# A change to a kernel

A Trainium2 kernel in raw Bass. Each change is traced through the code before it is run; then its result is given, and at the end why.

## The inputs

The reference program's inputs, by name, type and shape:

~~~text
x: float32 [32, 128, 512]
ctx_2048: float32 [32, 128, 512]
L0_attn_Wq: float32 [512, 512]
L0_attn_Wk: float32 [512, 512]
L0_attn_Wv: float32 [512, 512]
L0_attn_Wo: float32 [512, 512]
L0_xattn_gamma: float32 []
L0_ffn_w1: float32 [2048, 512]
L0_ffn_b1: float32 [2048]
L0_ffn_ln_g: float32 [2048]
L0_ffn_ln_b: float32 [2048]
L0_ffn_w2: float32 [512, 2048]
L0_ffn_b2: float32 [512]
~~~

## The kernel

This version passes the check below. Parts that the changes do not touch are left out, as marked.

~~~python
from contextlib import ExitStack
import concourse.bass as bass
import numpy as np
from concourse import mybir
F32 = mybir.dt.float32
F32R = mybir.dt.float32r
BF16 = mybir.dt.bfloat16
ALU = mybir.AluOpType
ACT = mybir.ActivationFunctionType
AX = mybir.AxisListType
P = 128
S = 128
D = 512
KC = D // P
NH = 16
DH = D // NH
HPC = P // DH
XH = 8
XD = S // XH
F = 2048
# ... lines 21 to 23 left out
PARTS = 2
# ... lines 25 to 28 left out
HALF = P // 2
# ... lines 30 to 32 left out
def later(b):
    return not (isinstance(b, int) and b == 0)
def pipeline(eng, NB, depth, step, also=None):
    for t in range(depth + 1):
        step(t, lambda k: k <= t)
        if also:
            also(t)
    with eng.Fori(depth + 1, NB) as t:
        step(t, lambda k: True)
    for t in range(NB, NB + depth):
        step(t, lambda k: t - k < NB)
def self_attention(nc, NB, t_in, scratch):
    with ExitStack() as ctx:
        def sb(name, shape, dt=F32):
            return ctx.enter_context(nc.sbuf_tensor("a_" + name, shape, dt))
        def sem(name):
            return ctx.enter_context(nc.semaphore("a_" + name))
        stage = [sb(f"stage{n}", [P, KC, D]) for n in range(4)]
        w_hi = sb("w_hi", [P, KC, 3 * D], F32R)
        w_lo = sb("w_lo", [P, KC, 3 * D], F32R)
        wo_hi = sb("wo_hi", [P, KC, D], F32R)
        wo_lo = sb("wo_lo", [P, KC, D], F32R)
        ident = sb("ident", [P, P])
        ident_b = sb("ident_b", [P, P], BF16)
        mask4 = sb("mask4", [P, HPC, P], BF16)
        cos = sb("cos", [P, DH])
        sin = sb("sin", [P, DH])
        xT = sb("xT", [P, D])
        xT_hi = sb("xT_hi", [P, KC, P], F32R)
        xT_lo = sb("xT_lo", [P, KC, P], F32R)
        x = sb("x", [P, D])
        q_raw = sb("q_raw", [P, D])
        q_sin = sb("q_sin", [P, D])
        q_rot = sb("q_rot", [P, D])
# ... lines 67 to 80 stand in the diff
        bn = sb("bn", [P, 6])
        mv = sb("mv", [P, 2])
        vare = sb("vare", [P, 1])
        neg_half = sb("neg_half", [P, 1])
        rstd = sb("rstd", [P, 1])
        x1 = sb("x1", [P, D])
        x1_part = sb("x1_part", [P, PARTS, D], F32R)
# ... lines 88 to 94 stand in the diff
        w_lo_done = sem("w_lo_done")
        pool_const = sem("pool_const")
        xT_ld = sem("xT_ld")
        x_ld = sem("x_ld")
        c_ld = sem("c_ld")
        x1_st = sem("x1_st")
        part_st = sem("part_st")
# ... lines 102 to 124 stand in the diff
        out_done = sem("out_done")
        sum_done = sem("sum_done")
        stat_done = sem("stat_done")
        rstd_done = sem("rstd_done")
        x1_done = sem("x1_done")
        x1_split = sem("x1_split")
        c_split = sem("c_split")
        pool_passed = sem("pool_passed")
        dve_passed = sem("dve_passed")
        CONSTS = 4 + HPC
        block = ctx.enter_context(nc.Block())
        @block.sync
        def _(sp):
            def load_weight(n, w):
                sp.dma_start(stage[n][:, :, :], t_in[w]).then_inc(w_ld[n], 16)
            def step(t, on):
# ... lines 141 to 149 left out
                if on(2):
                    b = t - 2
                    if later(b):
                        sp.wait_ge(sum_done, b)
                    sp.dma_start(x[:, :], rows(t_in["x"], b)).then_inc(x_ld, 16)
                    sp.wait_ge(c_split, 2 * b + 2)
                    for j in range(PARTS):
                        dst = scratch["c_part"][bass.ds(b * PARTS * P + j * P, P), :]
                        sp.dma_start(dst.rearrange("(d h) q -> h d q", h=XH), c_part[:, j, :].bitcast(F32)).then_inc(
                            cpart_st, 16)
                if on(3):
# ... lines 161 to 186 stand in the diff
            sp.wait_ge(cpart_st, 16 * PARTS * NB)
        @block.gpsimd
        def _(pool):
            pool.memset(neg_half[:, :], -0.5).then_inc(pool_const, 1)
            def copy(out, in_):
                pool.sem_inc(pool_passed, 1)
                return pool.tensor_scalar(out, in_, 1.0, 0.0, ALU.mult, ALU.add)
# ... lines 194 to 200 stand in the diff
                                   xT_hi[:, :, :].bitcast(F32), ALU.subtract).then_inc(xT_split, 1)
# ... lines 202 to 208 stand in the diff
                for e in range(2):
                    pool.tensor_tensor(s3[:, :, e:DH:2], q3[:, :, 1 - e:DH:2],
                                       sin[:, e:DH:2].unsqueeze(1).broadcast_to([P, NH, DH // 2]),
                                       ALU.mult).then_inc(q_rope, 1)
                pool.tensor_tensor(r3, q3, cos[:, :].unsqueeze(1).broadcast_to([P, NH, DH]),
                                   ALU.mult).then_inc(q_rope, 1)
                pool.wait_ge(q_rope, 4 * b + 3)
                pool.tensor_tensor(q_rot[:, :], q_rot[:, :], q_sin[:, :], ALU.add).then_inc(q_rope, 1)
            def split2(src, part, s, b):
                copy(part[:, 0, :], src).then_inc(s, 1)
                pool.wait_ge(s, 2 * b + 1)
                pool.tensor_tensor(part[:, 1, :], src, part[:, 0, :].bitcast(F32), ALU.subtract).then_inc(s, 1)
            def power(b):
                pool.wait_ge(stat_done, 3 * b + 3)
                if later(b):
                    pool.wait_ge(x1_done, b)
                pool.tensor_tensor(rstd[:, :], vare[:, :], neg_half[:, :], ALU.pow).then_inc(rstd_done, 1)
            def split_x1(b):
                pool.wait_ge(x1_done, b + 1)
                if later(b):
                    pool.wait_ge(part_st, 16 * PARTS * b)
                split2(x1[:, :], x1_part, x1_split, b)
            def split_ctx(b):
                pool.wait_ge(c_ld, 16 * b + 16)
                if later(b):
# ... lines 234 to 330 stand in the diff
                for e in range(2):
                    dve.tensor_tensor(s3[:, :, e:DH:2], k3[:, :, 1 - e:DH:2],
                                      sin[:, e:DH:2].unsqueeze(1).broadcast_to([P, NH, DH // 2]),
# ... lines 334 to 362 stand in the diff
                dve.wait_ge(stat_done, 3 * b + 1)
                dve.sem_inc(dve_passed, 1)
                dve.bn_aggr(mv[:, :], bn[:, :]).then_inc(stat_done, 1)
                dve.wait_ge(stat_done, 3 * b + 2)
                dve.tensor_scalar(vare[:, :], mv[:, 1:2], EPS, None, ALU.add).then_inc(stat_done, 1)
            def norm_x1(b):
                dve.wait_ge(rstd_done, b + 1)
                if later(b):
                    dve.wait_ge(x1_st, 16 * b)
# ... lines 372 to 419 stand in the diff
            pipeline(dve, NB, 2, step)
        @block.tensor
        def _(pe):
            def triple(out, a_hi, a_lo, b_hi, b_lo):
                n = 0
                for a, b in ((a_hi, b_hi), (a_hi, b_lo), (a_lo, b_hi)):
                    for c in range(KC):
                        last = pe.matmul(out, a[:, c, :], b[:, c, :], start=(n == 0), stop=(n == 3 * KC - 1))
# ... lines 428 to 533 stand in the diff
    UNITS = XH * KC
    STEPS = XH
    def half(e, n=ROWS):
        return slice(HALF * e, HALF * e + n)
    def bank_of(k):
        return k % 3
    with ExitStack() as ctx:
        def sb(name, shape, dt=F32):
            return ctx.enter_context(nc.sbuf_tensor("b_" + name, shape, dt))
        def sem(name):
            return ctx.enter_context(nc.semaphore("b_" + name))
        xs = [[sb(f"xs{p}{g}", [P, 2, D], F32R) for g in range(2)] for p in range(2)]
        cs = [[sb(f"cs{p}{g}", [P, 2, D], F32R) for g in range(2)] for p in range(2)]
        ident = sb("ident", [P, P])
        cT_in = sb("cT_in", [P, KC, S])
        vT = [sb(f"vT{p}", [P, KC, XH, 2 * XD]) for p in range(2)]
        prob = [sb(f"prob{i}", [P, D]) for i in range(8)]
        smax = [sb(f"smax{g}", [P, 2, 2, KC]) for g in range(2)]
        neg_max = [sb(f"neg_max{g}", [XG * KC, P]) for g in range(2)]
        max_part = [sb(f"max_part{g}", [XG * KC, PARTS, P], F32R) for g in range(2)]
        heads = [sb(f"heads{g}", [P, D]) for g in range(2)]
        den = sb("den", [P, XH * D // P])
        rcp = sb("rcp", [P, XH * D // P])
        gamma = sb("gamma", [P, 1])
        rden = sb("rden", [P, XH * D // P])
# ... lines 559 to 566 left out
        score_done = sem("score_done")
        exp_done = sem("exp_done")
        max_score = sem("max_score")
        max_done = sem("max_done")
# ... lines 571 to 574 left out
        av_done = sem("av_done")
# ... lines 576 to 578 left out
        rden_done = sem("rden_done")
# ... lines 580 to 590 left out
        def pairs(eng, pair):
            pair(0, True, False)
            if NB > 4:
                with eng.Fori(1, NB // 2 - 1) as s:
# ... lines 595 to 597 left out
        def _(sp):
            def load_stacks(s, p, g):
                b = 2 * s + p
                def part_rows(src, e, part, n):
                    rows_of = src[bass.ds(b * (PARTS * P) + part * P, n * P), :].rearrange(
                        "(r h) q -> r h q", h=XH)
                    return rows_of[:, XG * g + 2 * e:XG * g + 2 * e + 2, :]
                for e in range(2):
                    for band, part, n in X_BANDS:
                        at = HALF * e + XD * band
                        sp.dma_start(xs[p][g][at:at + n * XD, :, :].bitcast(F32),
                                     part_rows(scratch["x_part"], e, part, n)).then_inc(stack_ld[p][g], 16)
                    for band, part, n in C_BANDS:
                        at = HALF * e + XD * band
                        sp.dma_start(cs[p][g][at:at + n * XD, :, :].bitcast(F32),
# ... lines 613 to 619 left out
            def load_den(b):
                for g in range(2):
                    sp.wait_ge(heads_st[g], 16 * b + 16)
                    src = scratch["heads"][bass.ds(b * (2 * P) + g * P, P), :].rearrange(
                        "(h r) q -> h r q", r=2 * XD)[:, XD, :]
                    sp.dma_start(den[64 * g:64 * (g + 1), :], src).then_inc(den_ld, 16)
            def store_rden(b):
                sp.wait_ge(rden_done, 2 * b + 3)
                sp.dma_start(scratch["rden"][bass.ds(b * P, P), :], rden[:, :]).then_inc(rden_st, 16)
            sp.wait_ge(ones_done, 2)
            load_stacks(0, 0, 0)
            sp.dma_start(ident[:, :], t_in["ident"]).then_inc(const_ld, 16)
# ... lines 632 to 638 left out
            def load_weights(m, c):
                cols = slice(c * F, (c + 1) * F)
                sp.dma_start(ffn_stage[m][:, cols], t_in[("w1T", "w2T")[m]][:, cols]).then_inc(ffn_ld[m], 16)
            def step(s, p, first, last, load, weights=((), ())):
# ... lines 643 to 649 left out
                if load:
                    sp.wait_ge(score_done, PAIRS * t + PAIRS // 2)
# ... lines 652 to 657 left out
                if load:
                    sp.wait_ge(score_done, PAIRS * t + PAIRS)
# ... lines 660 to 678 left out
        def _(pool):
# ... lines 680 to 689 left out
            def values(s, p, first=False):
                b = 2 * s + p
                pool.wait_ge(cT_ld, 16 * b + 16)
                if not first:
                    pool.wait_ge(av_done, STEPS * (b - 1))
                pool.sem_inc(pool_passed, 1)
                pool.tensor_scalar(vT[p][:, :, :, 0:XD], cT_in[:, :, :].rearrange("p c (h d) -> p c h d", h=XH),
                                   1.0, 0.0, ALU.mult, ALU.add).then_inc(vT_done, 1)
            def store_max(s, p, g, first=False):
                at = 4 * (2 * s + p) + 2 * g
# ... lines 700 to 704 left out
                pool.tensor_scalar(max_part[g][:, 0, :], neg_max[g][:, :], 1.0, 0.0, ALU.mult, ALU.add).then_inc(
                    part_done, 1)
                pool.wait_ge(part_done, at + 1)
                pool.tensor_tensor(max_part[g][:, 1, :], neg_max[g][:, :], max_part[g][:, 0, :].bitcast(F32),
                                   ALU.subtract).then_inc(part_done, 1)
                pool.wait_ge(part_done, at + 2)
# ... lines 711 to 716 left out
            values(0, 0, first=True)
            store_max(0, 0, 0, first=True)
            def step(s, p, first, last):
                store_max(s, p, 1, first=first)
                if not last:
                    values(*after(s, p), first=first)
# ... lines 723 to 728 left out
        def _(act):
            def copy_heads(b, g, first=False):
                act.wait_ge(av_done, STEPS * b + KC * (g + 1))
                if not first:
                    act.wait_ge(heads_st[g], 16 * b)
                act.activation(heads[g][:, :], av_ps[:, :], ACT.Copy).then_inc(heads_done, 1)
            def evict_max(b, g, first=False):
# ... lines 736 to 738 left out
                act.activation(neg_max[g][:, :], m_ps[0][0:XG * KC, 0, 0:P], ACT.Copy).then_inc(neg_done, 1)
            def step(t, first, second=False, last=False):
                for n in range(STEPS):
                    for j in range(XG):
                        k = XG * n + j
                        if j % 2 == 0:
                            act.wait_ge(score_done, PAIRS * t + k // 2 + 1)
                        if j == 0 and not (first and n < 2):
                            act.wait_ge(av_done, STEPS * t + n - 1)
                        act.activation(prob[k % 8][:, :], e_ps[bank_of(k)][:, :], ACT.Exp, scale=0.25).then_inc(
                            exp_done, 1)
# ... lines 750 to 764 left out
        def _(dve):
            def pair_max(b, u):
# ... lines 767 to 769 left out
                dve.tensor_reduce(smax[g][:, :, j, qc], m_ps[u % 2][:, :, :], AX.X, ALU.max,
                                  negate=True).then_inc(max_done, 1)
            def reciprocals(b, first=False):
                dve.wait_ge(den_ld, 32 * b + 32)
                dve.reciprocal(rcp[:, :], den[:, :]).then_inc(rden_done, 1)
                dve.wait_ge(rden_done, 2 * b + 2)
                if not first:
                    dve.wait_ge(rden_st, 16 * b)
                dve.tensor_scalar(rden[:, :], rcp[:, :], gamma[:, 0:1], None, ALU.mult).then_inc(rden_done, 1)
            dve.memset(rcp[:, :], 0.0).then_inc(rden_done, 1)
            dve.wait_ge(rden_done, 1)
# ... lines 781 to 783 left out
            def step(s, p, first, second, last):
                t = 2 * s + p
                for n in range(STEPS):
# ... lines 787 to 791 left out
                    if last and n in (0, STEPS - 1):
                        m = min(n, 1)
                        dve.wait_ge(ffn_ld[m], 16 * KC)
                        for c in range(KC):
                            dve.tensor_reduce(ffn_abs[:, m, c:c + 1], ffn_stage[m][:, c * F:(c + 1) * F], AX.X,
                                              ALU.add, apply_absolute_value=True).then_inc(ffn_sums, 1)
# ... lines 798 to 804 left out
        def _(pe):
            def max_unit(s, p, u, first=False, after_mt=None):
# ... lines 807 to 811 left out
                if not (first and u < 2):
                    pe.wait_ge(max_done, PAIRS * b + u - 1)
# ... lines 814 to 819 left out
            def transpose_max(s, p, g, beside):
                pe.wait_ge(max_done, beside)
                pe.transpose(m_ps[0][0:XG * KC, 0, 0:P], smax[g][:, :, :, :].rearrange("p e b c -> p (e b c)"),
                             ident[:, :]).then_inc(mt_done, 1)
            def products(s, p, n, first=False):
                b = 2 * s + p
                g, lc = divmod(n, KC)
                pe.wait_ge(exp_done, UNITS * b + XG * n + XG)
# ... lines 828 to 831 left out
                for h in range(XG):
                    e, j = divmod(h, 2)
                    last = pe.matmul(av_ps[2 * XD * h:2 * XD * (h + 1), :], vT[p][:, lc, XG * g + h, :],
                                     prob[(XG * n + 2 * j + e) % 8][:, :], start=(lc == 0), stop=(lc == KC - 1))
                last.then_inc(av_done, 1)
            def score_unit(s, p, u, first):
# ... lines 838 to 842 left out
                if u >= 1:
                    pe.wait_ge(exp_done, UNITS * t + 2 * u - 1)
                elif not first:
                    pe.wait_ge(exp_done, UNITS * t)
# ... lines 847 to 849 left out
                last.then_inc(score_done, 1)
# ... lines 851 to 878 left out
def feed_forward(nc, NB, t_in, scratch, stage, w_abs, out):
    N1 = F // D
    B1_ROWS = 3
    LAG = 4
    with ExitStack() as ctx:
        def sb(name, shape, dt=F32):
            return ctx.enter_context(nc.sbuf_tensor("c_" + name, shape, dt))
        def sem(name):
            return ctx.enter_context(nc.semaphore("c_" + name))
# ... lines 888 to 893 left out
        ident = sb("ident", [P, P])
        ident_b = sb("ident_b", [P, P], BF16)
# ... lines 896 to 904 left out
        rden = sb("rden", [P, D])
# ... lines 906 to 1025 left out
        def _(sp):
            for c, d in ((ones[:, :], t_in["ones"]), (ident_b[:, :], t_in["ident_b"]), (ident[:, :], t_in["ident"])):
                sp.dma_start(c, d).then_inc(const_ld, 16)
            sp.dma_start(b1_in[:, :], t_in["b1"].unsqueeze(0)).then_inc(b1_ld, 16)
# ... lines 1030 to 1036 left out
            def step(t, on):
                if on(0):
                    if later(t):
                        sp.wait_ge(x2_sum_done, t)
                    src = scratch["heads"][bass.ds(t * (2 * P), 2 * P), :].rearrange(
                        "(h r) q -> h r q", r=2 * XD)[:, 0:XD, :]
                    sp.dma_start(head[:, :], src).then_inc(up_ld, 16)
                    src = scratch["rden"][bass.ds(t * XH, XH), :].unsqueeze(1).broadcast_to([XH, XD, D])
                    sp.dma_start(rden[:, :], src).then_inc(up_ld, 16)
# ... lines 1046 to 1058 left out
            pipeline(sp, NB, 8, step, also=vectors)
# ... lines 1060 to 1062 left out
        def _(pool):
# ... lines 1064 to 1067 left out
            pool.tensor_scalar(b1_rows[0:1, :], b1_in[:, :], 1.0, 0.0, ALU.mult, ALU.add).then_inc(b1_split, 1)
            pool.wait_ge(b1_split, 1)
            pool.tensor_tensor(b1_lo[:, :], b1_in[:, :], b1_rows[0:1, :].bitcast(F32), ALU.subtract).then_inc(b1_split, 1)
            def unshift(m, c):
                dst = (w1 if m == 0 else w2)[:, :, :].rearrange("p a b -> p (a b)")
                pool.wait_ge(w_clipped, KC * m + c + 1)
                pool.tensor_scalar(dst[:, c * F:(c + 1) * F], stage[m][:, c * F:(c + 1) * F], 1.0, -ROUND,
                                   ALU.mult, ALU.add).then_inc(w_done, 1)
            def x2_var(b):
                pool.wait_ge(up_stat, 2 * b + 2)
                pool.sem_inc(pool_passed, 1)
                pool.tensor_scalar(up_var[:, :], up_mv[:, 1:2], 1.0, EPS, ALU.mult, ALU.add).then_inc(up_var_done, 1)
# ... lines 1080 to 1084 left out
            def x2_ratio(b):
                pool.wait_ge(up_rstd_done, b + 1)
                pool.sem_inc(pool_passed, 1)
                pool.tensor_scalar(up_ratio[:, :], up_mv[:, 1:2], up_rstd[:, 0:1], up_rstd[:, 0:1], ALU.mult,
                                   ALU.mult).then_inc(up_ratio_done, 1)
            def x2_mean_square(b):
                pool.wait_ge(up_ratio_done, b + 1)
                pool.sem_inc(pool_passed, 1)
                pool.tensor_scalar(up_ms[:, :], up_ratio[:, :], 1.0, EPS, ALU.mult, ALU.add).then_inc(up_ms_done, 1)
# ... lines 1094 to 1098 left out
            def scale_heads(b):
# ... lines 1100 to 1102 left out
                pool.tensor_tensor(x2_head[:, :], head[:, :], rden[:, :], ALU.mult).then_inc(heads_scaled, 1)
            def mid_variance(b):
                pool.wait_ge(mid_ss_done, b + 1)
                pool.sem_inc(pool_passed, 1)
                pool.tensor_scalar(mid_var[:, :], mid_ss[:, :], 1.0 / F, EPS, ALU.mult, ALU.add).then_inc(
# ... lines 1108 to 1113 left out
            def undo_scale(b):
                pool.wait_ge(up_scales, 4 * b + 4)
                pool.sem_inc(pool_passed, 1)
                pool.tensor_scalar(up_undq[:, :], up_inv[:, :], w_scale[:, 0:1], 127.0, ALU.mult, ALU.mult).then_inc(
# ... lines 1118 to 1122 left out
                pool.tensor_scalar(up_undq_part[:, 0:2], up_undq[:, 0:1].broadcast_to([P, 2]), 1.0, 0.0, ALU.mult,
                                   ALU.add).then_inc(undq_done, 1)
                pool.wait_ge(undq_done, 3 * b + 2)
                pool.tensor_tensor(up_undq_part[:, 2:3], up_undq[:, :], up_undq_part[:, 0:1].bitcast(F32),
                                   ALU.subtract).then_inc(undq_done, 1)
            def take_scale(b, new=True):
# ... lines 1129 to 1133 left out
                pool.tensor_scalar(up_dq_move[:, 0:LAG - 1], up_dq[:, 0:LAG - 1], 1.0, 0.0, ALU.mult, ALU.add).then_inc(
# ... lines 1135 to 1210 left out
        def _(act):
            act.wait_ge(pool_const, 3)
            def scale(m, c):
# ... lines 1214 to 1216 left out
                act.activation(part, part, ACT.Identity, bias=magic[:, 0:1],
                               scale=w_scale[:, m:m + 1]).then_inc(w_scaled, 1)
            def h_square(b):
# ... lines 1220 to 1222 left out
                act.activation(square[:, :], h_act[:, :], ACT.Square, bias=mid_neg[:, 0:1],
                               accum_out=mid_ss[:, 0:1]).then_inc(mid_ss_done, 1)
# ... lines 1225 to 1238 left out
            def silu(b):
# ... lines 1240 to 1244 left out
                act.activation(h_act[:, :], h_ps[:, :, :].rearrange("p n d -> p (n d)"), ACT.Silu,
                               scale=up_dq[:, LAG - 1:LAG]).then_inc(silu_done, 1)
# ... lines 1247 to 1256 left out
            def round_h(b):
                act.wait_ge(dn_scales, 3 * b + 3)
                act.activation(h_ln[:, :], h_ln[:, :], ACT.Identity, bias=magic[:, 0:1],
                               scale=dn_q[:, 0:1]).then_inc(rounded, 1)
# ... lines 1261 to 1459 left out
        def _(pe):
# ... lines 1461 to 1464 left out
            def transpose_h(b, g):
# ... lines 1466 to 1468 left out
                for c in range(8):
                    at = (8 * g + c) * P
# ... lines 1471 to 1514 left out
def decoder_layer(nc, NB, t_in, out):
# ... lines 1516 to 1522 left out
    rden = dram("scratch_rden", [NB * XH, D])
# ... lines 1524 to 1545 left out
def kernel(**inputs):
# ... lines 1547 to 1550 left out
    NB = x.shape[0]
# ... lines 1552 to 1574 left out
~~~

## The check

Each version is built for the chip and then run in the instruction-level simulator with its race detector on. The run must end, and the outputs must be finite and agree with the reference within bounds. A version can fail by a data race, a semaphore race, a deadlock, NaN or inf, wrong values, a read of memory that it has not written, or a refusal by the build. The simulator fills memory that was never written with NaN and refuses most reads of bytes that still belong to an earlier tile. The race detector takes semaphore waits and drains, with what follows from them, as order. Queue order serves between TensorE's matmuls and transposes, except in the row-tile case below; on another engine it does not order a compute instruction's write after an earlier compute instruction's read, whatever the distance. It also counts as data races, when nothing orders them, two engines on one PSUM bank and 32-partition quadrant, reads included; two matmuls from different row tiles of one tiling mode into one bank and quadrant; and two Pool instructions in which different Q7 cores both read or both write the same 16 partitions, the cores being counted from each operand's start partition. A wait on an engine's compute instruction covers its earlier compute instructions. Most reads of SBUF or PSUM bytes last written under another tensor's name are refused, padding included.

## Change 1, to the kernel above

~~~diff
--- before.py
+++ after.py
@@ -67,14 +67,15 @@
         k_sin = sb("k_sin", [P, D])
         k_cos = sb("k_cos", [P, D])
         k_rot = sb("k_rot", [P, D])
-        v1 = sb("v1", [P, NH, DH + 1])
+        v = sb("v", [P, KC, HPC, DH])
         qT = sb("qT", [P, KC, P])
-        kT = sb("kT", [P, KC, HPC, P])
-        smax = sb("smax", [P, NH])
-        prob = sb("prob", [P, NH, P])
-        probT = sb("probT", [P, NH, P])
-        rden = sb("rden", [P, NH])
-        o = sb("o", [P, NH, DH])
+        kT = sb("kT", [P, KC, P])
+        neg_max = sb("neg_max", [P, HPC, KC])
+        prob = sb("prob", [P, HPC, KC, P])
+        probT = sb("probT", [P, HPC, KC, P])
+        den = sb("den", [P, HPC, KC])
+        rden = sb("rden", [P, KC, HPC])
+        oT = sb("oT", [P, KC, P])
         oT_hi = sb("oT_hi", [P, KC, P], F32R)
         oT_lo = sb("oT_lo", [P, KC, P], F32R)
         x1_sum = sb("x1_sum", [P, D])
@@ -88,7 +89,7 @@
         c_in = sb("c_in", [P, D])
         c_part = sb("c_part", [P, PARTS, D], F32R)
         bank = [ctx.enter_context(nc.psum_tensor(f"a_bank{i}", [P, D], F32)) for i in range(8)]
-        v_ps, q_ps, k_ps, o_ps = bank[4], bank[5], bank[6], bank[7]
+        s_ps, (v_ps, q_ps, k_ps, o_ps) = bank[:4], bank[4:]
         w_ld = [sem(f"w_ld{n}") for n in range(4)]
         const_ld = sem("const_ld")
         w_hi_done = sem("w_hi_done")
@@ -102,23 +103,26 @@
         cpart_st = sem("cpart_st")
         xT_hi_done = sem("xT_hi_done")
         xT_split = sem("xT_split")
-        proj_done = sem("proj_done")
+        q_proj = sem("q_proj")
+        k_proj = sem("k_proj")
+        v_proj = sem("v_proj")
         q_raw_done = sem("q_raw_done")
         v_done = sem("v_done")
         q_rope = sem("q_rope")
         k_rope = sem("k_rope")
-        tr_done = sem("tr_done")
-        trT_done = sem("trT_done")
-        score_done = sem("score_done")
-        smax_done = sem("smax_done")
-        sub_done = sem("sub_done")
+        q_tr = sem("q_tr")
+        k_tr = sem("k_tr")
+        qT_done = sem("qT_done")
+        kT_done = sem("kT_done")
+        score_done = [sem(f"score_done{j}") for j in range(HPC)]
+        max_done = sem("max_done")
         exp_done = sem("exp_done")
-        pT_done = sem("pT_done")
+        prob_tr = sem("prob_tr")
         pT_act = sem("pT_act")
         pT_dve = sem("pT_dve")
+        rden_done = sem("rden_done")
+        spread_done = sem("spread_done")
         av_done = sem("av_done")
-        rden_done = sem("rden_done")
-        o_done = sem("o_done")
         oT_done = sem("oT_done")
         oT_hi_done = sem("oT_hi_done")
         oT_lo_done = sem("oT_lo_done")
@@ -161,26 +165,28 @@
                     b = t - 3
                     sp.wait_ge(x1_done, b + 1)
                     sp.dma_start(rows(scratch["x1"], b), x1[:, :]).then_inc(x1_st, 16)
+                if on(4):
+                    b = t - 4
                     sp.wait_ge(x1_split, 2 * b + 2)
                     for j in range(PARTS):
                         dst = scratch["x_part"][bass.ds(b * PARTS * P + j * P, P), :]
                         sp.dma_start(dst.rearrange("(d h) q -> h d q", h=XH), x1_part[:, j, :].bitcast(F32)).then_inc(
                             part_st, 16)
-            load_weight(1, "wkT")
+            load_weight(0, "wqT")
             step(0, lambda k: k == 0)
             for c, d in ((ident[:, :], t_in["ident"]), (ident_b[:, :], t_in["ident_b"]), (cos[:, :], t_in["cos"]),
                          (sin[:, :], t_in["sin"])):
                 sp.dma_start(c, d).then_inc(const_ld, 16)
             for h in range(HPC):
                 sp.dma_start(mask4[:, h, :], t_in["mask"]).then_inc(const_ld, 16)
-            load_weight(0, "wqT")
+            load_weight(1, "wkT")
             load_weight(2, "wvT")
             load_weight(3, "woT")
-            for t in range(1, 4):
+            for t in range(1, 5):
                 step(t, lambda k: k <= t)
-            with sp.Fori(4, NB) as t:
+            with sp.Fori(5, NB) as t:
                 step(t, lambda k: True)
-            for t in range(NB, NB + 3):
+            for t in range(NB, NB + 4):
                 step(t, lambda k: t - k < NB)
             sp.wait_ge(x1_st, 16 * NB)
             sp.wait_ge(part_st, 16 * PARTS * NB)
@@ -194,7 +200,9 @@
             def split_xT(b):
                 pool.wait_ge(xT_ld, 16 * b + 16)
                 if later(b):
-                    pool.wait_ge(proj_done, 3 * b)
+                    pool.wait_ge(q_proj, b)
+                    pool.wait_ge(k_proj, b)
+                    pool.wait_ge(v_proj, b)
                 copy(xT_hi[:, :, :], xT[:, :].rearrange("p (c n) -> p c n", c=KC)).then_inc(xT_hi_done, 1)
                 pool.wait_ge(xT_hi_done, b + 1)
                 pool.tensor_tensor(xT_lo[:, :, :], xT[:, :].rearrange("p (c n) -> p c n", c=KC),
@@ -202,7 +210,7 @@
             def rope_q(b):
                 pool.wait_ge(q_raw_done, b + 1)
                 if later(b):
-                    pool.wait_ge(tr_done, 2 * b)
+                    pool.wait_ge(q_tr, b)
                 q3 = q_raw[:, :].rearrange("p (h d) -> p h d", h=NH)
                 s3 = q_sin[:, :].rearrange("p (h d) -> p h d", h=NH)
                 r3 = q_rot[:, :].rearrange("p (h d) -> p h d", h=NH)
@@ -234,97 +242,98 @@
                     pool.wait_ge(cpart_st, 16 * PARTS * b)
                 split2(c_in[:, :], c_part, c_split, b)
             def step(t, on):
+                if on(2):
+                    split_ctx(t - 2)
+                if on(4):
+                    split_x1(t - 4)
+                if on(1):
+                    rope_q(t - 1)
+                if on(3):
+                    power(t - 3)
                 if on(0):
                     split_xT(t)
-                if on(1):
-                    split_ctx(t - 1)
-                if on(3):
-                    power(t - 3)
-                    split_x1(t - 3)
-                if on(0):
-                    rope_q(t)
             pool.wait_ge(pool_const, 1)
             pool.wait_ge(const_ld, 16 * CONSTS)
-            pipeline(pool, NB, 3, step)
+            pipeline(pool, NB, 4, step)
         @block.scalar
         def _(act):
-            for n in (1, 0, 2, 3):
+            for n in range(4):
                 act.wait_ge(w_ld[n], 16)
                 dst = w_hi[:, :, n * D:(n + 1) * D] if n < 3 else wo_hi[:, :, :]
                 act.activation(dst, stage[n][:, :, :], ACT.Copy).then_inc(w_hi_done, 1)
             def query(b):
-                act.wait_ge(proj_done, 3 * b + 2)
+                act.wait_ge(q_proj, b + 1)
                 if later(b):
                     act.wait_ge(q_rope, 4 * b)
-                act.activation(q_raw[:, :], q_ps[:, :], ACT.Copy).then_inc(q_raw_done, 1)
+                act.activation(q_raw[:, :], q_ps[:, :], ACT.Copy,
+                               scale=float(1.0 / np.sqrt(np.float32(DH)))).then_inc(q_raw_done, 1)
             def values(b):
-                act.wait_ge(proj_done, 3 * b + 3)
-                if later(b):
-                    act.wait_ge(av_done, 2 * b)
-                else:
-                    act.wait_ge(rden_done, 1)
-                act.activation(v1[:, :, 0:DH], v_ps[:, :].rearrange("p (h d) -> p h d", h=NH),
-                               ACT.Copy).then_inc(v_done, 1)
+                act.wait_ge(v_proj, b + 1)
+                if later(b):
+                    act.wait_ge(av_done, b)
+                act.activation(v[:, :, :, :].rearrange("p c j d -> p (c j d)"), v_ps[:, :], ACT.Copy).then_inc(
+                    v_done, 1)
+            def q_transposed(b):
+                act.wait_ge(q_tr, b + 1)
+                if later(b):
+                    for j in range(HPC):
+                        act.wait_ge(score_done[j], b)
+                act.activation(qT[:, :, :], q_ps[:, :].rearrange("p (c n) -> p c n", c=KC), ACT.Copy).then_inc(
+                    qT_done, 1)
             def k_transposed(b):
-                act.wait_ge(tr_done, 2 * b + 1)
-                if later(b):
-                    act.wait_ge(score_done, 4 * b)
-                for j in range(HPC):
-                    lo, hi = DH * j, DH * (j + 1)
-                    last = act.activation(kT[lo:hi, :, j, :],
-                                          k_ps[lo:hi, :].rearrange("p (c n) -> p c n", c=KC), ACT.Copy)
-                last.then_inc(trT_done, 1)
-            def q_transposed(b):
-                act.wait_ge(tr_done, 2 * b + 2)
-                if later(b):
-                    act.wait_ge(score_done, 4 * b)
-                act.activation(qT[:, :, :], q_ps[:, :].rearrange("p (c n) -> p c n", c=KC),
-                               ACT.Copy).then_inc(trT_done, 1)
-            def exponentials(b, g):
-                act.wait_ge(sub_done, 4 * b + 2 * g + 2)
-                act.activation(prob[:, 8 * g:8 * g + 8, :], prob[:, 8 * g:8 * g + 8, :], ACT.Exp,
-                               scale=float(1.0 / np.sqrt(np.float32(DH)))).then_inc(exp_done, 1)
-            def prob_transposed(b, g):
-                act.wait_ge(pT_done, 4 * b + g + 1)
-                if g == 0 and later(b):
-                    act.wait_ge(av_done, 2 * b - 1)
-                act.activation(probT[:, 4 * g:4 * g + 4, :], bank[g][:, :].rearrange("p (h n) -> p h n", h=4),
-                               ACT.Copy).then_inc(pT_act, 1)
+                act.wait_ge(k_tr, b + 1)
+                act.activation(kT[:, :, :], k_ps[:, :].rearrange("p (c n) -> p c n", c=KC), ACT.Copy).then_inc(
+                    kT_done, 1)
+            def exponentials(b, j):
+                act.wait_ge(max_done, 4 * b + j + 1)
+                if later(b):
+                    act.wait_ge(prob_tr, 4 * b - 3 + j)
+                    act.wait_ge(rden_done, b)
+                for c in range(KC):
+                    last = act.activation(prob[:, j, c, :], s_ps[j][:, c * P:(c + 1) * P], ACT.Exp,
+                                          bias=neg_max[:, j, c:c + 1], accum_out=den[:, j, c:c + 1])
+                last.then_inc(exp_done, 1)
+            def prob_transposed(b, j):
+                act.wait_ge(prob_tr, 4 * b + j + 1)
+                if later(b):
+                    act.wait_ge(av_done, b)
+                act.activation(probT[:, j, :, :], s_ps[j][:, :].rearrange("p (c n) -> p c n", c=KC), ACT.Copy).then_inc(
+                    pT_act, 1)
             def out_high(b):
                 act.wait_ge(oT_done, b + 1)
                 if later(b):
                     act.wait_ge(out_done, b)
-                act.activation(oT_hi[:, :, :], o_ps[:, :].rearrange("p (c n) -> p c n", c=KC),
-                               ACT.Copy).then_inc(oT_hi_done, 1)
+                act.activation(oT_hi[:, :, :], oT[:, :, :], ACT.Copy).then_inc(oT_hi_done, 1)
             def step(t, on):
                 if on(1):
-                    exponentials(t - 1, 0)
+                    exponentials(t - 1, 2)
                 if on(0):
                     query(t)
+                if on(1):
+                    exponentials(t - 1, 3)
+                    values(t - 1)
+                    prob_transposed(t - 1, 0)
+                    prob_transposed(t - 1, 2)
+                if on(0):
+                    q_transposed(t)
                     k_transposed(t)
                 if on(1):
-                    exponentials(t - 1, 1)
-                    prob_transposed(t - 1, 0)
-                    prob_transposed(t - 1, 1)
+                    out_high(t - 1)
                 if on(0):
-                    values(t)
-                    q_transposed(t)
-                if on(1):
-                    out_high(t - 1)
+                    exponentials(t, 0)
+                    exponentials(t, 1)
             pipeline(act, NB, 1, step)
         @block.vector
         def _(dve):
-            dve.memset(kT[:, :, :, :].rearrange("p c j n -> p (c j n)"), 0.0).then_inc(k_rope, 1)
-            dve.memset(v1[:, :, :].rearrange("p h d -> p (h d)"), 1.0).then_inc(rden_done, 1)
-            for done, n in enumerate((1, 0, 2, 3)):
-                dve.wait_ge(w_hi_done, done + 1)
+            for n in range(4):
+                dve.wait_ge(w_hi_done, n + 1)
                 hi, lo = ((w_hi[:, :, n * D:(n + 1) * D], w_lo[:, :, n * D:(n + 1) * D]) if n < 3
                           else (wo_hi[:, :, :], wo_lo[:, :, :]))
                 dve.tensor_tensor(lo, stage[n][:, :, :], hi.bitcast(F32), ALU.subtract).then_inc(w_lo_done, 1)
             def rope_k(b):
-                dve.wait_ge(proj_done, 3 * b + 1)
-                if later(b):
-                    dve.wait_ge(tr_done, 2 * b - 1)
+                dve.wait_ge(k_proj, b + 1)
+                if later(b):
+                    dve.wait_ge(k_tr, b)
                 k3 = k_ps[:, :].rearrange("p (h d) -> p h d", h=NH)
                 s3 = k_sin[:, :].rearrange("p (h d) -> p h d", h=NH)
                 c3 = k_cos[:, :].rearrange("p (h d) -> p h d", h=NH)
@@ -334,29 +343,29 @@
                                       ALU.mult).then_inc(k_rope, 1)
                 dve.tensor_tensor(c3, k3, cos[:, :].unsqueeze(1).broadcast_to([P, NH, DH]),
                                   ALU.mult).then_inc(k_rope, 1)
-                dve.wait_ge(k_rope, 4 * b + 4)
+                dve.wait_ge(k_rope, 4 * b + 3)
                 dve.tensor_tensor(k_rot[:, :], k_cos[:, :], k_sin[:, :], ALU.add).then_inc(k_rope, 1)
             def out_low(b):
                 dve.wait_ge(oT_hi_done, b + 1)
-                dve.tensor_tensor(oT_lo[:, :, :], o_ps[:, :].rearrange("p (c n) -> p c n", c=KC),
-                                  oT_hi[:, :, :].bitcast(F32), ALU.subtract).then_inc(oT_lo_done, 1)
-            def maxima(b, g):
-                dve.wait_ge(score_done, 4 * b + g + 1)
-                dve.tensor_reduce(smax[:, 4 * g:4 * g + 4], bank[g][:, :].rearrange("p (h n) -> p h n", h=4), AX.X,
-                                  ALU.max).then_inc(smax_done, 1)
-            def shift(b, g):
-                dve.wait_ge(smax_done, 4 * b + g + 1)
-                if later(b):
-                    dve.wait_ge(pT_done, 4 * b - 3 + g)
-                dve.tensor_tensor(prob[:, 4 * g:4 * g + 4, :], bank[g][:, :].rearrange("p (h n) -> p h n", h=4),
-                                  smax[:, 4 * g:4 * g + 4].unsqueeze(2).broadcast_to([P, 4, P]),
-                                  ALU.subtract).then_inc(sub_done, 1)
+                dve.tensor_tensor(oT_lo[:, :, :], oT[:, :, :], oT_hi[:, :, :].bitcast(F32),
+                                  ALU.subtract).then_inc(oT_lo_done, 1)
+            def maxima(b, j):
+                dve.wait_ge(score_done[j], b + 1)
+                if later(b):
+                    dve.wait_ge(exp_done, 4 * b - 3 + j)
+                dve.tensor_reduce(neg_max[:, j, :], s_ps[j][:, :].rearrange("p (c n) -> p c n", c=KC), AX.X, ALU.max,
+                                  negate=True).then_inc(max_done, 1)
+            def denominators(b):
+                dve.wait_ge(exp_done, 4 * b + 4)
+                if later(b):
+                    dve.wait_ge(spread_done, b)
+                dve.reciprocal(rden[:, :, :], den[:, :, :].rearrange("p j c -> p c j")).then_inc(rden_done, 1)
             def residual(b):
                 dve.wait_ge(out_done, b + 1)
                 dve.wait_ge(x_ld, 16 * b + 16)
                 if later(b):
                     dve.wait_ge(x1_done, b)
-                dve.tensor_tensor(x1_sum[:, :], v_ps[:, :], x[:, :], ALU.add).then_inc(sum_done, 1)
+                dve.tensor_tensor(x1_sum[:, :], o_ps[:, :], x[:, :], ALU.add).then_inc(sum_done, 1)
             def statistics(b):
                 dve.wait_ge(sum_done, b + 1)
                 dve.bn_stats(bn[:, :], x1_sum[:, :]).then_inc(stat_done, 1)
@@ -372,48 +381,39 @@
                     dve.wait_ge(x1_split, 2 * b)
                 dve.tensor_scalar(x1[:, :], x1_sum[:, :], mv[:, 0:1], rstd[:, 0:1], ALU.subtract,
                                   ALU.mult).then_inc(x1_done, 1)
-            def prob_transposed(b, g):
-                dve.wait_ge(pT_done, 4 * b + g + 1)
-                if g == 2 and later(b):
-                    dve.wait_ge(av_done, 2 * b)
-                dve.tensor_copy(probT[:, 4 * g:4 * g + 4, :],
-                                bank[g][:, :].rearrange("p (h n) -> p h n", h=4)).then_inc(pT_dve, 1)
-            def normalise(b, g):
-                av = (o_ps, bank[0])[g]
-                a3 = av[:, 0:8 * (DH + 1)].rearrange("p (h d) -> p h d", h=8)
-                dve.wait_ge(av_done, 2 * b + 1 + g)
-                dve.reciprocal(rden[:, 8 * g:8 * g + 8], a3[:, :, DH]).then_inc(rden_done, 1)
-                dve.wait_ge(rden_done, 2 * b + 2 + g)
-                if later(b):
-                    dve.wait_ge(oT_done, b)
-                dve.tensor_tensor(o[:, 8 * g:8 * g + 8, :], a3[:, :, 0:DH],
-                                  rden[:, 8 * g:8 * g + 8].unsqueeze(2).broadcast_to([P, 8, DH]),
-                                  ALU.mult).then_inc(o_done, 1)
+            def prob_transposed(b, j):
+                dve.wait_ge(prob_tr, 4 * b + j + 1)
+                if later(b):
+                    dve.wait_ge(av_done, b)
+                dve.tensor_copy(probT[:, j, :, :], s_ps[j][:, :].rearrange("p (c n) -> p c n", c=KC)).then_inc(
+                    pT_dve, 1)
+            def normalise(b):
+                dve.wait_ge(spread_done, b + 1)
+                dve.wait_ge(av_done, b + 1)
+                if later(b):
+                    dve.wait_ge(oT_lo_done, b)
+                dve.tensor_tensor(oT[:, :, :], o_ps[:, :].rearrange("p (c n) -> p c n", c=KC),
+                                  v_ps[:, :].rearrange("p (c n) -> p c n", c=KC), ALU.mult).then_inc(oT_done, 1)
             def step(t, on):
+                if on(2):
+                    residual(t - 2)
+                    statistics(t - 2)
                 if on(1):
-                    maxima(t - 1, 0)
-                    shift(t - 1, 0)
-                    maxima(t - 1, 1)
+                    prob_transposed(t - 1, 1)
+                    denominators(t - 1)
                 if on(0):
                     rope_k(t)
-                if on(2):
-                    out_low(t - 2)
                 if on(1):
-                    shift(t - 1, 1)
-                    maxima(t - 1, 2)
-                    maxima(t - 1, 3)
-                    shift(t - 1, 2)
-                    shift(t - 1, 3)
-                if on(2):
-                    residual(t - 2)
+                    prob_transposed(t - 1, 3)
+                    normalise(t - 1)
+                if on(0):
+                    maxima(t, 0)
                 if on(1):
-                    prob_transposed(t - 1, 2)
-                    prob_transposed(t - 1, 3)
-                    normalise(t - 1, 0)
-                if on(2):
-                    statistics(t - 2)
-                if on(1):
-                    normalise(t - 1, 1)
+                    out_low(t - 1)
+                if on(0):
+                    maxima(t, 1)
+                    maxima(t, 2)
+                    maxima(t, 3)
                 if on(2):
                     norm_x1(t - 2)
             dve.wait_ge(const_ld, 16 * CONSTS)
@@ -428,106 +428,94 @@
                         n += 1
                 return last
             def project(b, n):
-                ps = (q_ps, k_ps, v_ps)[n]
-                if n == 1:
+                ps, done = ((q_ps, q_proj), (k_ps, k_proj), (v_ps, v_proj))[n]
+                if n == 0:
                     pe.wait_ge(xT_split, b + 1)
                 if not later(b):
-                    pe.wait_ge(w_lo_done, (2, 1, 3)[n])
-                if n < 2 and later(b):
-                    pe.wait_ge(trT_done, 2 * b - n)
-                if n == 2 and later(b):
-                    if isinstance(b, int) and b == 1:
-                        pe.wait_ge(v_done, 1)
-                    else:
-                        pe.wait_ge(sum_done, b - 1)
+                    pe.wait_ge(w_lo_done, n + 1)
+                else:
+                    pe.wait_ge((qT_done, kT_done, oT_done)[n], b)
                 cols = slice(n * D, (n + 1) * D)
-                triple(ps[:, :], xT_hi, xT_lo, w_hi[:, :, cols], w_lo[:, :, cols]).then_inc(proj_done, 1)
-            def transpose(b, src, dst, ready, at):
-                pe.wait_ge(ready, at)
+                triple(ps[:, :], xT_hi, xT_lo, w_hi[:, :, cols], w_lo[:, :, cols]).then_inc(done, 1)
+            def transpose(src, dst, done):
                 for c in range(KC):
                     last = pe.transpose(dst[:, c * P:(c + 1) * P], src[:, c * P:(c + 1) * P], ident[:, :])
-                last.then_inc(tr_done, 1)
-            def scores(b, c):
-                if c == 0:
-                    pe.wait_ge(trT_done, 2 * b + 2)
-                if later(b):
-                    if c < 2:
-                        pe.wait_ge(pT_act, 2 * b - 1 + c)
-                    else:
-                        pe.wait_ge(pT_dve, 2 * b - 3 + c)
-                    if c == 0:
-                        pe.wait_ge(o_done, 2 * b)
-                pe.matmul(bank[c][:, :], qT[:, c, :], kT[:, c, :, :].rearrange("p j n -> p (j n)"),
-                          start=True, stop=False)
-                pe.matmul(bank[c][:, :], ident_b[:, :], mask4[:, :, :].rearrange("p j n -> p (j n)"),
-                          start=False, stop=True).then_inc(score_done, 1)
-            def transpose_out(b):
-                pe.wait_ge(o_done, 2 * b + 2)
+                last.then_inc(done, 1)
+            def transpose_q(b):
+                pe.wait_ge(q_rope, 4 * b + 4)
+                transpose(q_rot, q_ps, q_tr)
+            def transpose_k(b):
+                pe.wait_ge(k_rope, 4 * b + 4)
+                transpose(k_rot, k_ps, k_tr)
+            def scores(b):
+                pe.wait_ge(qT_done, b + 1)
+                pe.wait_ge(kT_done, b + 1)
+                if later(b):
+                    pe.wait_ge(pT_act, 2 * b)
+                    pe.wait_ge(pT_dve, 2 * b)
+                for j in range(HPC):
+                    pe.matmul(s_ps[j][:, :], ident_b[:, :], mask4[:, :, :].rearrange("p j n -> p (j n)"),
+                              start=True, stop=False)
                 for c in range(KC):
-                    last = pe.transpose(o_ps[:, c * P:(c + 1) * P],
-                                        o[:, c * HPC:(c + 1) * HPC, :].rearrange("p h d -> p (h d)"), ident[:, :])
-                last.then_inc(oT_done, 1)
+                    for j in range(HPC):
+                        r = slice(DH * j, DH * (j + 1))
+                        mm = pe.matmul(s_ps[j][:, c * P:(c + 1) * P], qT[r, c, :], kT[r, c, :],
+                                       start=False, stop=(c == KC - 1))
+                        if c == KC - 1:
+                            mm.then_inc(score_done[j], 1)
+            def transpose_prob(b, j):
+                pe.wait_ge(exp_done, 4 * b + j + 1)
+                for c in range(KC):
+                    last = pe.transpose(s_ps[j][:, c * P:(c + 1) * P], prob[:, j, c, :], ident[:, :])
+                last.then_inc(prob_tr, 1)
+            def spread(b):
+                pe.wait_ge(rden_done, b + 1)
+                pe.wait_ge(v_done, b + 1)
+                for c in range(KC):
+                    last = pe.matmul(v_ps[:, c * P:(c + 1) * P],
+                                     rden[:, c, :].unsqueeze(2).broadcast_to([P, HPC, DH]), ident[:, :],
+                                     start=True, stop=True)
+                last.then_inc(spread_done, 1)
+            def attend(b):
+                pe.wait_ge(pT_act, 2 * b + 2)
+                pe.wait_ge(pT_dve, 2 * b + 2)
+                if later(b):
+                    pe.wait_ge(sum_done, b)
+                for c in range(KC):
+                    for j in range(HPC):
+                        last = pe.matmul(o_ps[DH * j:DH * (j + 1), c * P:(c + 1) * P], v[:, c, j, :],
+                                         probT[:, j, c, :], start=True, stop=True)
+                last.then_inc(av_done, 1)
             def out_projection(b):
                 pe.wait_ge(oT_hi_done, b + 1)
                 pe.wait_ge(oT_lo_done, b + 1)
-                if isinstance(b, int) and b == NB - 1:
-                    pe.wait_ge(v_done, NB)
-                else:
-                    pe.wait_ge(v_done, b + 2)
                 if not later(b):
                     pe.wait_ge(w_lo_done, 4)
-                triple(v_ps[:, :], oT_hi, oT_lo, wo_hi, wo_lo).then_inc(out_done, 1)
-            def transpose_prob(b, g):
-                pe.wait_ge(exp_done, 2 * b + g // 2 + 1)
-                for h in range(4 * g, 4 * g + 4):
-                    last = pe.transpose(bank[g][:, (h % 4) * P:(h % 4 + 1) * P], prob[:, h, :], ident[:, :])
-                last.then_inc(pT_done, 1)
-            def attend(b, g):
-                av = (o_ps, bank[0])[g]
-                if g == 0:
-                    pe.wait_ge(v_done, b + 1)
-                    pe.wait_ge(pT_act, 2 * b + 2)
-                    if later(b):
-                        pe.wait_ge(oT_lo_done, b)
-                else:
-                    pe.wait_ge(pT_dve, 2 * b + 2)
-                for h in range(8):
-                    last = pe.matmul(av[:, h * (DH + 1):(h + 1) * (DH + 1)], probT[:, 8 * g + h, :],
-                                     v1[:, 8 * g + h, :], start=True, stop=True)
-                last.then_inc(av_done, 1)
+                triple(o_ps[:, :], oT_hi, oT_lo, wo_hi, wo_lo).then_inc(out_done, 1)
             def step(t, on):
-                if on(2):
-                    transpose_prob(t - 2, 3)
-                    attend(t - 2, 0)
-                    attend(t - 2, 1)
-                if on(1):
-                    transpose(t - 1, q_rot, q_ps, q_rope, 4 * (t - 1) + 4)
-                if on(0):
-                    project(t, 1)
-                if on(1):
-                    scores(t - 1, 0)
-                if on(2):
-                    transpose_out(t - 2)
-                if on(1):
-                    scores(t - 1, 1)
-                    scores(t - 1, 2)
                 if on(0):
                     project(t, 0)
-                if on(1):
-                    scores(t - 1, 3)
-                if on(2):
-                    out_projection(t - 2)
-                if on(0):
-                    transpose(t, k_rot, k_ps, k_rope, 4 * t + 5)
                 if on(1):
                     transpose_prob(t - 1, 0)
                     transpose_prob(t - 1, 1)
                 if on(0):
+                    project(t, 1)
+                if on(1):
+                    transpose_prob(t - 1, 2)
+                    transpose_prob(t - 1, 3)
+                    spread(t - 1)
+                if on(0):
+                    transpose_q(t)
+                    transpose_k(t)
+                if on(1):
+                    attend(t - 1)
+                if on(0):
+                    scores(t)
                     project(t, 2)
                 if on(1):
-                    transpose_prob(t - 1, 2)
+                    out_projection(t - 1)
             pe.wait_ge(const_ld, 16 * CONSTS)
-            pipeline(pe, NB, 2, step)
+            pipeline(pe, NB, 1, step)
 def cross_attention(nc, NB, t_in, scratch, ffn_stage, ffn_abs):
     XG = XH // 2
     PAIRS = XH * KC // 2
~~~

### Trace

1. Hunks in order.
 - Buffers: `v1`, `smax` and `o` go. `v`, `neg_max`, `den` and `oT` come, and `kT` shrinks from [P,KC,HPC,P] to [P,KC,P].
 - Banks: `s_ps` is `bank[:4]`; `v_ps, q_ps, k_ps, o_ps` stay banks 4 to 7.
 - Semaphores: `proj_done` and `tr_done` split by role; `score_done` becomes four; `spread_done`, `prob_tr` and `max_done` are new.
 - SP: `wqT` is loaded first; the x1 parts move to `on(4)`.
 - Pool: new order, depth 4.
 - ACT: scaled query, exp with bias and `accum_out`, `out_high` from `oT`.
 - DVE: memsets removed; `maxima` negated; `denominators` added and `normalise` rewritten.
 - PE: 32-row scores, `spread`, transposed `attend`, depth 1.

2. Removed memsets: does a count or byte still depend on them? `k_rope` now gains 2+1+1 per trip, and the waits became `4 * b + 3` and `4 * b + 4`. For b=0 these are 3 and 4, for b=5 they are 23 and 24. `rden_done` gains one per trip and is waited at `b` or `b + 1`. `kT` no longer needs zeros, since `kT[r, c, :]` uses only rows that `k_transposed` wrote. `den` and `neg_max` are fully written over j and c before use. The counts agree.

3. SBUF: `kT` falls from 8192 to 2048 bytes per partition, `v1` from 2112 to 2048, and `oT` takes the size of `o`. Space shrinks.

4. SP and Pool at a middle trip t. SP waits `c_split` 2(t-2)+2, met by `split_ctx(t - 2)` in Pool step t. SP `on(3)` waits `x1_done` t-2, from `norm_x1(t-3)` in DVE step t-1, which needs `power(t - 3)` in Pool step t. Before that power, Pool runs `split_x1(t - 4)`, needing `x1_done` t-3 from DVE step t-2, and `rope_q(t - 1)`, needing the query of trip t-1. Nothing points forward. The last trips drain at SP step NB+3 and Pool step NB+3. The left-out SP lines 141 to 149 are not judged.

5. PE against ACT and DVE, trips 0, 1, middle, NB. Trip 0 is q, k, both transposes, `scores(0)`, v. In trip 1 `project(1, 0)` waits `qT_done` 1, then `transpose_prob(0, 0)` waits `exp_done` 1, and ACT issued exponentials 0 and 1 at the end of its step 0. ACT then does `exponentials(0, 2)`, `query(1)` (needs `q_proj` 2, already issued by PE), `exponentials(0, 3)`. That gives `exp_done` 4, so DVE makes `rden_done` 1 and `spread(0)` proceeds. `transpose_q(1)` needs Pool step 2, whose `split_ctx(0)` depends only on SP loads. At trip t, `project(t, 2)` waits `oT_done` t from `normalise(t-1)`, whose `spread(t-1)` and `attend(t-1)` precede it on PE. On PE and ACT, step NB runs only its `on(1)` parts. No cycle appears.

6. Bank reuse. `attend(b)` writes `o_ps` after `sum_done` b, so `residual(b-1)` has read it. `spread(b)` waits `v_done` b+1, so ACT has finished with `v_ps`. `scores(b)` waits `pT_act` and `pT_dve` 2b, so all four banks are evicted. `transpose_prob` waits `exp_done`, which follows `max_done`. These accesses are ordered.

7. SBUF reuse. `prob` is rewritten after `prob_tr` 4b-3+j; `den` after `rden_done` b; `neg_max` after `exp_done` 4b-3+j; `rden` after `spread_done` b; `oT` after `oT_lo_done` b, which follows `oT_hi_done`. `k_transposed` carries no score wait, but `q_transposed`, earlier on the same queue, waited every `score_done[j]`. Each write after a read has its wait.

8. Row tiles: do different row tiles share a bank in `scores`? Tile j covers rows 32j to 32j+31 and writes only `s_ps[j]`, so the four tiles use four banks. The mask matmul is a full 128-row one with `start=True` on all 512 columns; later matmuls with `start=False` find the bits set and add. `score_done[j]` sits on the last matmul of its own tile. This satisfies the Trainium skill's PSUM page on separate row tiles and on accumulation.

9. `attend`: `o_ps[DH * j:DH * (j + 1), ...]` puts column tile j in quadrant j, and each output is one complete `start=True` product, so bits cleared in a quadrant lose no data. `v[:, c, j, :]` is head 4c+j in `v_ps` column order, and `probT[:, j, c, :]` is the same head.

10. `spread`: the stationary operand is `rden[:, c, :]` repeated DH times, times `ident`. Output partition 32j+d, column q holds `rden[q, c, j]`, the layout of `o_ps`. The query scale moved to `query`, and exp of score minus maximum keeps the softmax. The algebra is right provided both factors are read.

11. `normalise`: how many PSUM inputs does it have? `dve.tensor_tensor(oT[:, :, :], o_ps[:, :].rearrange(...), v_ps[:, :].rearrange(...), ALU.mult)`. `o_ps` is `bank[7]`, `v_ps` is `bank[4]`, both made by `nc.psum_tensor`. The removed version multiplied one PSUM view by SBUF `rden`; `residual` adds PSUM to SBUF `x`; `rope_k` uses PSUM with SBUF `sin` or `cos`. Only this instruction takes two PSUM tensors. The Trainium skill's PSUM page says a VectorE instruction may take at most one tensor input from PSUM, and that given two the chip reads the second as zeros and reports no error. Neither input is a pointer scalar.

12. Following it: `oT` becomes `o_ps` times 0, which is 0 on every trip. `oT_hi` and `oT_lo` are 0, `out_projection` gives 0, and `residual` yields `x` alone. `bn_stats` on `x` is finite, so `x1` is a finite normalised `x` without attention. No NaN arises, and every semaphore still counts.

13. Weighing. Waits, banks, row tiles and layouts held where printed. The one fault found is the two-PSUM product, met on every trip and every schedule. Because the skill describes it as silent, finite wrong values are the likeliest result. A refusal by the build is second, and a simulator that multiplies both banks as written would let the version pass. The forecast is wrong values from `normalise`.

Verdict before the run: it gives wrong values (chance of passing: 32 in 100).

### Result

The version was refused by the build.

~~~text
AssertionError: tensor_tensor: in0 and in1 cannot both be in PSUM; an instruction reads at most one non-scalar input from PSUM (copy one to SBUF first)
  line 420, in _: pipeline(dve, NB, 2, step)
  line 37, in pipeline: step(t, lambda k: k <= t)
  line 408, in step: normalise(t - 1)
  line 395, in normalise: dve.tensor_tensor(oT[:, :, :], o_ps[:, :].rearrange("p (c n) -> p c n", c=KC),
~~~

## Trying a fix

Step 11 found this fault. The assertion names `in0` and `in1` both in PSUM: `o_ps`, bank 7, and `v_ps`, bank 4, in the `tensor_tensor` at line 395, reached through `normalise(t - 1)` at line 408. The build refused it, where the step expected silent zeros.

~~~diff
--- before.py
+++ after.py
@@ -123,4 +123,5 @@
         rden_done = sem("rden_done")
         spread_done = sem("spread_done")
+        factor_done = sem("factor_done")
         av_done = sem("av_done")
         oT_done = sem("oT_done")
@@ -390,9 +391,11 @@
             def normalise(b):
                 dve.wait_ge(spread_done, b + 1)
+                if later(b):
+                    dve.wait_ge(oT_lo_done, b)
+                dve.tensor_copy(oT[:, :, :], v_ps[:, :].rearrange("p (c n) -> p c n", c=KC)).then_inc(factor_done, 1)
                 dve.wait_ge(av_done, b + 1)
-                if later(b):
-                    dve.wait_ge(oT_lo_done, b)
-                dve.tensor_tensor(oT[:, :, :], o_ps[:, :].rearrange("p (c n) -> p c n", c=KC),
-                                  v_ps[:, :].rearrange("p (c n) -> p c n", c=KC), ALU.mult).then_inc(oT_done, 1)
+                dve.wait_ge(factor_done, b + 1)
+                dve.tensor_tensor(oT[:, :, :], o_ps[:, :].rearrange("p (c n) -> p c n", c=KC), oT[:, :, :],
+                                  ALU.mult).then_inc(oT_done, 1)
             def step(t, on):
                 if on(2):
~~~

The factors now reach SBUF in `oT`, and the product takes one PSUM input. `oT_lo_done` guards the copy against earlier readers, and `factor_done`, one per trip, orders the product after it. `oT_done` still counts one, so its waits stand, and no buffer is added; one semaphore is. The main risk is a fault the refusal hid: the 32-row score tiles after a full-row mask product, or the broadcast stationary operand in `spread`. A pass is more likely than not. Chance of passing: 74 in 100.

The patched version was refused by the build.

~~~text
AssertionError: matmul: the stationary operand (lhsT) lowers to [[16, 128], [1, 4], [0, 32]], which must be a [K, M] pattern with exactly one free dimension (got 3 dims including the partition dim); slice or rearrange lhsT so its free dims merge (the compiler back end: "RHS AP can only have one free dimension")
  line 521, in _: pipeline(pe, NB, 1, step)
  line 37, in pipeline: step(t, lambda k: k <= t)
  line 509, in step: spread(t - 1)
  line 478, in spread: last = pe.matmul(v_ps[:, c * P:(c + 1) * P],
~~~

### A second try, on top of the first

The first fault is gone: the vector block now builds, and one that the refusal hid shows in the tensor block. The message refuses the stationary operand of the `spread` matmul at line 478, in trip 1, where `on(1)` calls `spread(t - 1)`. `rden[:, c, :].unsqueeze(2).broadcast_to([P, HPC, DH])` lowers to 128 partitions at a row of KC * HPC = 16 elements, then HPC = 4 heads at step 1, then DH = 32 repeats at step 0. Steps 1 and 0 do not merge, so two free dimensions remain where one is allowed. The change added this line. The 128 columns must lie contiguously in SBUF before the matmul. `denominators` can write each reciprocal 32 times; keeping `den` in head order, at HPC * c + j, leaves its broadcast input two free dimensions.

~~~diff
--- before.py
+++ after.py
@@ -74,6 +74,6 @@
         prob = sb("prob", [P, HPC, KC, P])
         probT = sb("probT", [P, HPC, KC, P])
-        den = sb("den", [P, HPC, KC])
-        rden = sb("rden", [P, KC, HPC])
+        den = sb("den", [P, NH])
+        rden = sb("rden", [P, NH, DH])
         oT = sb("oT", [P, KC, P])
         oT_hi = sb("oT_hi", [P, KC, P], F32R)
@@ -293,5 +293,6 @@
                 for c in range(KC):
                     last = act.activation(prob[:, j, c, :], s_ps[j][:, c * P:(c + 1) * P], ACT.Exp,
-                                          bias=neg_max[:, j, c:c + 1], accum_out=den[:, j, c:c + 1])
+                                          bias=neg_max[:, j, c:c + 1],
+                                          accum_out=den[:, HPC * c + j:HPC * c + j + 1])
                 last.then_inc(exp_done, 1)
             def prob_transposed(b, j):
@@ -361,5 +362,5 @@
                 if later(b):
                     dve.wait_ge(spread_done, b)
-                dve.reciprocal(rden[:, :, :], den[:, :, :].rearrange("p j c -> p c j")).then_inc(rden_done, 1)
+                dve.reciprocal(rden[:, :, :], den[:, :].unsqueeze(2).broadcast_to([P, NH, DH])).then_inc(rden_done, 1)
             def residual(b):
                 dve.wait_ge(out_done, b + 1)
@@ -477,5 +478,5 @@
                 for c in range(KC):
                     last = pe.matmul(v_ps[:, c * P:(c + 1) * P],
-                                     rden[:, c, :].unsqueeze(2).broadcast_to([P, HPC, DH]), ident[:, :],
+                                     rden[:, HPC * c:HPC * (c + 1), :].rearrange("p h d -> p (h d)"), ident[:, :],
                                      start=True, stop=True)
                 last.then_inc(spread_done, 1)
~~~

Each stationary slice is now four whole heads of 32 contiguous values, so it merges to 128 columns, as the removed `o` operand did. Column 32j + d still holds head 4c + j. No count or wait changes, and `rden` grows from 64 to 2048 bytes per partition, within the 6144 that `kT` gave up. `attend` with its column tiles has not been built yet, and the run itself may show a further fault, but a pass is likelier. Chance of passing: 77 in 100.

The patched version passed the check.

The patched version passed, so the two repairs suffice together for this check; it was not run on a chip. The patch cures both refusals and adds no order beyond need. It gives up the product straight from two banks and the compact `rden`. The second cause's "must lie contiguously" is too strong: the message asks for "exactly one free dimension", which a constant step would also give.

## Why change 1 failed

A VectorE instruction may take at most one tensor input from PSUM; the Trainium skill's PSUM page states the limit, and the build enforces it while the instruction is being made. Before the change, `normalise` met it by taking its second factor from SBUF.

A second limit was broken in `spread`: a stationary operand is a [K, M] pattern with one free dimension, so a view that repeats elements at step 0 inside a stepped dimension does not fit. The removed `transpose_out` met that limit with slices of `o` whose head and feature dimensions merged.

Both refusals come while instructions are being made; no values or semaphores come into them.

On a chip. The build refuses this version, so no program exists and nothing reaches a chip.

The trace in hindsight. Step 11 reached the right line and the right limit. Step 13 went wrong: "Because the skill describes it as silent, finite wrong values are the likeliest result." That took the page's account of an instruction already executing as a forecast of how this check would fail. Step 12 built on the same assumption by following zeros to `x1`.

Before the run, the printed code already showed that both operands come from `nc.psum_tensor`, so their memory is known when the call is made, and the check lists a refusal by the build among the ways to fail. A fixed limit on operand placement, decidable at the call, belonged first under refusal, with wrong values as the fallback.

Step 10 worked out the algebra of `spread` without asking whether "`rden[:, c, :]` repeated DH times" can be a stationary operand. The second refusal came from that pattern, a fault that step 13's "The one fault found" leaves out. The waits that steps 5 to 7 traced were run only in the patched version, which passed.

To carry over. When a change gives a VectorE instruction a PSUM view as an input, check where every tensor input lives, pointer scalars apart: at most one may be in PSUM, and a `tensor_tensor` with two is refused here at build. A page that calls the same pair silent does not say that the builder accepts it. For a matmul, check also that the stationary operand merges to one free dimension; a broadcast inside it may not.
